# A change to a kernel

A Trainium2 kernel in raw Bass. Each change is traced through the code before it is run; then its result is given, and at the end why.

## The inputs

From the reference program:

~~~python
kernel_name = 'mk_flamingo_gated_d4_seqx_r8_74ab02'
~~~

The reference program's inputs, by name, type and shape:

~~~text
x: float32 [32, 128, 128]
ctx_2048: float32 [32, 128, 256]
itok_Bx1_68_817: int32 [32, 1]
mask_BxS2_fk1: float32 [32, 128]
mask_BxS2_if0: int32 [32, 128]
g_xattn: float32 [4]
g_ffn: float32 [4]
L0_xattn_W_src: float32 [256, 256]
L0_xattn_b_src: float32 [256]
L0_xattn_W_tgt: float32 [128, 128]
L0_xattn_b_tgt: float32 [128]
L0_xattn_W_out: float32 [128, 256]
L0_xattn_b_out: float32 [128]
L0_ffn_W_gate: float32 [128, 8]
L0_ffn_b_gate: float32 [8]
L0_ffn_W1: float32 [8, 128, 128]
L0_ffn_b1: float32 [8, 128]
L0_ffn_W2: float32 [8, 128, 128]
L0_ffn_b2: float32 [8, 128]
L1_xattn_W_in: float32 [128, 128]
L1_xattn_b_in: float32 [128]
L1_xattn_g_res: float32 [128]
L1_xattn_g_init: float32 [256]
L1_ffn_router_w: float32 [128, 16]
L1_ffn_wg_r: float32 [16, 128, 32]
L1_ffn_wu_r: float32 [16, 128, 32]
L1_ffn_wd_r: float32 [16, 32, 128]
L1_ffn_wg_s: float32 [2, 128, 64]
L1_ffn_wu_s: float32 [2, 128, 64]
L1_ffn_wd_s: float32 [2, 64, 128]
L2_xattn_Wq: float32 [128, 1024]
L2_xattn_Wkv: float32 [256, 2048]
L2_xattn_null_kv: float32 [2, 64]
L2_xattn_Wout: float32 [1024, 128]
L2_xattn_ln_scale: float32 [128]
L2_xattn_ln_bias: float32 [128]
L2_ffn_attention_mask: float32 [4, 1, 512, 512]
L2_ffn_position_ids: int32 [4, 512]
L2_ffn_router_w: float32 [128, 1]
L2_ffn_router_b: float32 [1]
L2_ffn_wq: float32 [128, 128]
L2_ffn_wk: float32 [128, 128]
L2_ffn_wv: float32 [128, 128]
L2_ffn_wo: float32 [128, 128]
L2_ffn_w1: float32 [128, 512]
L2_ffn_w2: float32 [512, 128]
L2_ffn_ln1: float32 [128]
L2_ffn_ln2: float32 [128]
L3_xattn_b: float32 [128]
L3_ffn_W_exp: float32 [128, 512]
L3_ffn_b_exp: float32 [512]
L3_ffn_up_weights: float32 [9, 256, 2, 2]
L3_ffn_up_bias: float32 [512]
L3_ffn_down_weights: float32 [9, 256, 2, 2]
L3_ffn_W_con: float32 [512, 128]
L3_ffn_b_con: float32 [128]
L3_ffn_down_bias: float32 [128]
~~~

## The kernel

This version passes the check below. Parts that the changes do not touch are left out, as marked.

~~~python
from contextlib import ExitStack
import concourse.bass as bass
from concourse import mybir
F32 = mybir.dt.float32
BF16 = mybir.dt.bfloat16
I32 = mybir.dt.int32
U32 = mybir.dt.uint32
ALU = mybir.AluOpType
ACT = mybir.ActivationFunctionType
AX = mybir.AxisListType
P = 128
NB = 32
D = 128
# ... lines 14 to 22 left out
SEL = 16
# ... lines 24 to 26 left out
def bc(ap, shape):
    return ap.broadcast_to(shape)
def setup_block(nc, K, A):
    with ExitStack() as c:
        def sb(name, shape, dt=F32):
            return c.enter_context(nc.sbuf_tensor(name, shape, dt))
        def sem(name):
            return c.enter_context(nc.semaphore(name))
        gates = sb("gates", [P, 8])
        mask32 = sb("mask32", [NB, P])
        len32i = sb("len32i", [NB, 1], I32)
# ... lines 38 to 44 stand in the diff
        upto = sb("upto", [P, P])
        iota_row = sb("iota_row", [P, P])
# ... lines 47 to 57 left out
        with nc.Block() as block:
            @block.sync
            def _(sp):
                sp.dma_start(gates[:, 0:4], bc(A["g_xattn"].rearrange("(o g) -> o g", o=1), [P, 4])).then_inc(small_loaded, 16)
                sp.dma_start(gates[:, 4:8], bc(A["g_ffn"].rearrange("(o g) -> o g", o=1), [P, 4])).then_inc(small_loaded, 16)
                sp.dma_start(mask32[:, :], A["mask_BxS2_fk1"]).then_inc(small_loaded, 16)
                sp.dma_start(len32i[:, :], A["itok_Bx1_68_817"]).then_inc(small_loaded, 16)
                sp.dma_start(iota32[:, :], bc(A["c_iota"], [NB, P])).then_inc(small_loaded, 16)
                sp.dma_start(kb32[:, :], bc(A["L3_xattn_b"].rearrange("(o k) -> o k", o=1), [NB, P])).then_inc(small_loaded, 16)
                sp.dma_start(lens_i[:, :], A["lensT"]).then_inc(lens_loaded, 16)
                sp.dma_start(upto[:, :], A["c_upto"]).then_inc(lens_loaded, 16)
                sp.dma_start(iota_row[:, :], bc(A["c_iota"], [P, P])).then_inc(lens_loaded, 16)
                xv = A["x"].rearrange("b t f -> t b f")
# ... lines 71 to 78 left out
            def _(v):
                n = [0]
                def link(ins):
                    n[0] += 1
                    ins.then_inc(chain, 1)
                    v.wait_ge(chain, n[0])
                nc.vector.memset(K.ones_row[:, :], 1.0)
                nc.vector.memset(K.ones_bf[:, :], 1.0)
                nc.vector.memset(K.ones_f[:, :], 1.0)
                nc.vector.memset(K.neg_half[:, :], -0.5)
                v.wait_ge(small_loaded, 96)
# ... lines 90 to 101 stand in the diff
                link(nc.vector.tensor_scalar(ends[:, :], K.J[:, 0, 0:NB], -1.0, None, ALU.add))
                link(nc.vector.tensor_scalar(wrap[:, :], ends[:, :], 0.0, float(P), ALU.is_lt, ALU.mult))
# ... lines 104 to 114 left out
                link(nc.vector.tensor_scalar(K.plug[:, :], K.plug[:, :], float(P - 1), None, ALU.min))
            @block.tensor
            def _(pe):
# ... lines 118 to 120 left out
                for b in range(NB):
                    m = nc.tensor.matmul(K.J[:, 1, b:b + 1], ends_hot[:, b, :], K.ones_bf[:, 0:1], start=True, stop=True)
# ... lines 123 to 125 left out
def ln_statistics(nc, K, v, chain):
# ... lines 127 to 129 left out
    nc.vector.tensor_tensor(K.mean[:, :], even_mean, odd_mean, ALU.add).then_inc(chain, 1)
    nc.vector.tensor_tensor(a[:, :], even_mean, odd_mean, ALU.subtract).then_inc(chain, 1)
    nc.vector.tensor_tensor(b2[:, :], even_m2, odd_m2, ALU.add).then_inc(chain, 1)
    v.wait_ge(chain, 3)
    nc.vector.tensor_scalar(K.mean[:, :], K.mean[:, :], 0.5, None, ALU.mult).then_inc(chain, 1)
# ... lines 135 to 140 left out
class Attention:
# ... lines 142 to 159 left out
        def sem(name):
            return c.enter_context(nc.semaphore(f"{tag}_{name}"))
        self.scores_ready = sem("scores_ready")
        self.max_ready = sem("max_ready")
# ... lines 164 to 172 left out
        self.ln_chain = sem("ln_chain")
# ... lines 174 to 200 left out
    def wait_bank(self, pe, it, kind, k):
# ... lines 202 to 205 left out
        for back in range(i - 2, i - n - 2, -2):
            ahead0, (kind0, k0) = self.j_steps[back % n]
            turn = it + (ahead0 - own_ahead - (1 if back < 0 else 0))
# ... lines 209 to 221 left out
    def sb(name, shape, dt=F32):
        return c.enter_context(nc.sbuf_tensor(f"{tag}_{name}", shape, dt))
    B = Buffers()
    B.shift = sb("shift", [P, 2, 4])
# ... lines 226 to 238 left out
        m = nc.tensor.transpose(K.T[:, s, h * P:(h + 1) * P], B.exp[:, s, h, :], K.w["ident"][:, :])
# ... lines 240 to 249 left out
def dve_shift(nc, K, v, a, B, it, k, g, scale, clamp=False):
    u = a.unit(it, k, g)
    s = (a.groups * k + g) % 2
    scores = K.S[:, s, :].rearrange("p (h k) -> p h k", h=4)
# ... lines 254 to 261 left out
def act_exp(nc, K, act, a, B, it, k, g, scale, null=False):
# ... lines 263 to 291 left out
    for own in (slice(0, G4), slice(G4, NB)):
# ... lines 293 to 295 left out
    own = bass.ds(b, 1)
# ... lines 297 to 307 left out
def layer0_attention(nc, K, A):
    H, HD = 8, 16
    HALF = H // 2
    C = 32
    scale = float(HD) ** -0.5
    with ExitStack() as c:
        def sb(name, shape, dt=F32):
            return c.enter_context(nc.sbuf_tensor(f"l0_{name}", shape, dt))
        def sem(name):
            return c.enter_context(nc.semaphore(f"l0_{name}"))
        ctxT = sb("ctxT", [P, 4, 2, P])
        mask_bc = sb("mask_bc", [P, NB, P])
        neg_rows = sb("neg_rows", [P, NB * P], BF16)
        head4 = sb("head4", [P, HALF])
# ... lines 322 to 324 left out
        xn = sb("xn", [P, 2, D])
        xnT = sb("xnT", [P, 5, P])
        qT = sb("qT", [P, 2, P])
        kT = sb("kT", [P, 2, P])
        kz = sb("kz", [P, 2, HALF, P])
        vx = sb("vx", [P, 3, H, C])
        top = sb("top", [P, 2, H])
# ... lines 332 to 343 left out
        constants_set = sem("constants_set")
        bias_summed = sem("bias_summed")
        bias_ready = sem("bias_ready")
        ln_chain = sem("ln_chain")
# ... lines 348 to 353 left out
        keys_ready = sem("keys_ready")
# ... lines 355 to 358 left out
        scores_ready = sem("scores_ready")
        max_ready = sem("max_ready")
# ... lines 361 to 374 left out
        with nc.Block() as block:
# ... lines 376 to 399 left out
            def _(pe):
                ident = K.w["ident"]
                pe.wait_ge(K.w_loaded[0], K.w_count[0])
                def turn_x(b):
                    pe.wait_ge(xn_ready, b + 1)
                    need(pe, v_copied, b)
                    need(pe, x_done, b - 4)
                    nc.tensor.transpose(K.J[:, 0, 0:P], xn[:, b % 2, :], ident[:, :]).then_inc(x_turned, 1)
# ... lines 408 to 413 left out
                def values(b):
                    pe.wait_ge(xT_copied, b + 1)
                    for j in range(2):
                        m = nc.tensor.matmul(K.J[:, 0, 0:P], ctxT[:, b % 4, j, :], K.w["w_src"][:, j, D:2 * D], start=(j == 0), stop=(j == 1))
                    m.then_inc(v_ready, 1)
# ... lines 419 to 422 left out
                def score(b):
# ... lines 424 to 433 left out
                    m.then_inc(scores_ready, 1)
                def turn(b):
                    pe.wait_ge(exp_ready, b + 1)
                    need(pe, turned_copied, b)
                    for h in range(H):
                        m = nc.tensor.transpose(K.T[:, h // 4, (h % 4) * P:(h % 4 + 1) * P], exp[:, b % 2, h, :], ident[:, :])
                    m.then_inc(turned, 1)
                def attend(b):
                    pe.wait_ge(turned_copied, b + 1)
                    pe.wait_ge(v_copied, b + 1)
                    need(pe, upd_copied, b - 1)
                    for h in range(H):
                        g, j = divmod(h, 4)
                        m = nc.tensor.matmul(K.O[C * j:C * j + C, b % 2, g * P:(g + 1) * P], vx[:, b % 3, h, :], expT[:, h, :],
                                             start=True, stop=True)
                    m.then_inc(summed, 1)
                def turn_sums(b):
                    pe.wait_ge(sums_copied, b + 1)
                    for g in range(2):
                        m = nc.tensor.transpose(K.O[:, b % 2, 2 * P + g * P:2 * P + (g + 1) * P], sums[:, g, :], ident[:, :])
                    m.then_inc(sums_turned, 1)
                def turn_update(b):
                    pe.wait_ge(upd_ready, b + 1)
                    nc.tensor.transpose(K.O[:, b % 2, 0:P], upd[:, b % 2, :], ident[:, :]).then_inc(upd_turned, 1)
# ... lines 458 to 463 left out
                pe.wait_ge(constants_set, 3)
                nc.tensor.matmul(K.O[:, 0, 0:P], b_v_all[:, :], K.w["w_out0"][:, 1, :], start=True, stop=False)
                nc.tensor.matmul(K.O[:, 0, 0:P], K.ones_row[0:1, :], K.w["b_out0"][0:1, :], start=False, stop=True).then_inc(bias_summed, 1)
                turn_x(0)
                keys(0)
                values(0)
# ... lines 470 to 472 left out
                for b in range(NB + 3):
# ... lines 474 to 484 stand in the diff
                        query(b + 1)
                    if b > 2:
# ... lines 487 to 494 stand in the diff
                ln_statistics(nc, K, v, ln_chain)
                nc.vector.memset(vx[:, :, :, HD + 1:C], 0.0)
                nc.vector.memset(vx[:, :, :, HD:HD + 1], 1.0).then_inc(constants_set, 1)
                v.wait_ge(K.w_loaded[0], K.w_count[0])
                nc.vector.tensor_reduce(head4[:, :], K.w["head16"][:, :].rearrange("p (e l) -> p l e", e=2), AX.X, ALU.add)\
                    .then_inc(constants_set, 1)
                v.wait_ge(b_v_loaded, 16)
                nc.vector.tensor_scalar(b_v_all[:, :], K.ones_f[:, :], b_v[:, 0:1], None, ALU.mult).then_inc(constants_set, 1)
                v.wait_ge(K.gates_ready, 1)
                v.wait_ge(bias_summed, 1)
                nc.vector.tensor_scalar(gate_bias[:, :], K.O[:, 0, 0:P], K.tg[:, 0:1], None, ALU.mult).then_inc(bias_ready, 1)
                grid = K.S[:, :, :].rearrange("p a (h k) -> p (a h) k", k=P)
                def copy_query(b):
# ... lines 508 to 510 left out
                    nc.vector.scalar_tensor_tensor(out=qT[:, b % 2, :], in0=K.J[:, 1, 0:P], scalar=K.w["b_tgt"][:, 0:1],
                                                   in1=mask_bc[:, b, :], op0=ALU.add, op1=ALU.mult).then_inc(q_copied, 1)
                def largest(b):
                    v.wait_ge(scores_ready, b + 1)
                    nc.vector.tensor_reduce(top[:, b % 2, :], grid, AX.X, ALU.max).then_inc(max_ready, 1)
                def shift(b):
                    s = b % 2
                    v.wait_ge(max_ready, b + 1)
                    nc.vector.tensor_tensor(exp[:, s, :, :], grid, bc(top[:, s, :].unsqueeze(2), [P, H, P]), ALU.subtract)\
                        .then_inc(shifted, 1)
                def divide(b):
                    strips = K.O[:, b % 2, 2 * P:4 * P].rearrange("p (h c) -> p h c", c=C)
                    v.wait_ge(sums_turned, b + 1)
                    nc.vector.reciprocal(rec[:, :].unsqueeze(2), strips[:, :, HD:HD + 1]).then_inc(recip_ready, 1)
                    v.wait_ge(recip_ready, b + 1)
                    nc.vector.tensor_tensor(upd[:, b % 2, :].rearrange("p (h d) -> p h d", h=H), strips[:, :, 0:HD],
                                            bc(rec[:, :].unsqueeze(2), [P, H, HD]), ALU.mult).then_inc(upd_ready, 1)
# ... lines 528 to 532 left out
                def statistics(b):
                    v.wait_ge(x_done, b + 1)
                    nc.vector.bn_stats(K.st6[:, b, :], K.x[:, b, :])
# ... lines 536 to 538 left out
                    nc.vector.bn_stats(K.st6c[:, b, :], K.ctx[:, b, :])
                copy_query(0)
# ... lines 541 to 550 stand in the diff
                        finish(b - 3)
                        statistics(b - 3)
                        context_statistics(b - 3)
            @block.scalar
            def _(act):
                act.wait_ge(constants_set, 1)
                def copy_x(b):
                    act.wait_ge(x_turned, b + 1)
                    nc.scalar.copy(xnT[:, b % 5, :], K.J[:, 0, 0:P]).then_inc(xT_copied, 1)
                def copy_keys(b):
                    act.wait_ge(k_ready, b + 1)
                    need(act, keys_ready, b - 1)
                    nc.scalar.activation(kT[:, b % 2, :], K.J[:, 1, 0:P], ACT.Identity, bias=K.w["b_srck"][:, 0:1]).then_inc(k_copied, 1)
                def copy_values(b):
                    act.wait_ge(v_ready, b + 1)
                    nc.scalar.copy(vx[:, b % 3, :, 0:HD], K.J[:, 0, 0:P].rearrange("p (h d) -> p h d", h=H)).then_inc(v_copied, 1)
                def exponent(b):
                    act.wait_ge(shifted, b + 1)
                    nc.scalar.activation(exp[:, b % 2, :, :], exp[:, b % 2, :, :], ACT.Exp, scale=scale).then_inc(exp_ready, 1)
                def copy_turned(b):
                    act.wait_ge(turned, b + 1)
                    nc.scalar.copy(expT[:, :, :], K.T[:, :, :].rearrange("p a (h k) -> p (a h) k", k=P)).then_inc(turned_copied, 1)
                def copy_sums(b):
                    act.wait_ge(summed, b + 1)
                    nc.scalar.copy(sums[:, :, :], K.O[:, b % 2, 0:2 * P].rearrange("p (g t) -> p g t", g=2)).then_inc(sums_copied, 1)
# ... lines 576 to 594 stand in the diff
                        copy_update(b - 2)
            @block.gpsimd
            def _(pool):
                pool.wait_ge(ln_chain, 7)
                def rstd(own):
                    nc.gpsimd.tensor_tensor(K.rstd[:, own], K.var[:, own], K.neg_half[:, own], ALU.pow).then_inc(rstd_ready, 1)
                def normalise(b):
                    pool.wait_ge(rstd_ready, 1 if b < G4 else 2)
                    need(pool, x_turned, b - 1)
                    nc.gpsimd.tensor_scalar(xn[:, b % 2, :], K.x[:, b, :], K.mean[:, b:b + 1], K.rstd[:, b:b + 1],
                                            ALU.subtract, ALU.mult).then_inc(xn_ready, 1)
                def mask_keys(b):
                    pool.wait_ge(k_copied, b + 1)
                    need(pool, scores_ready, b - 1)
                    nc.gpsimd.tensor_tensor(kz[:, b % 2, :, :], bc(kT[:, b % 2, :].unsqueeze(1), [P, HALF, P]),
                                            bc(head4[:, :].unsqueeze(2), [P, HALF, P]), ALU.mult).then_inc(keys_ready, 1)
# ... lines 611 to 613 left out
                rstd(slice(0, G4))
                normalise(0)
                normalise(1)
                pool.wait_ge(constants_set, 2)
# ... lines 618 to 675 left out
def middle_layers(nc, K, A):
    import math
    import numpy as np
    E = EXPERTS0
    R = EXPERTS1
# ... lines 681 to 688 left out
    with ExitStack() as c:
        def sb(name, shape, dt=F32):
            return c.enter_context(nc.sbuf_tensor(f"m_{name}", shape, dt))
        def sem(name):
            return c.enter_context(nc.semaphore(f"m_{name}"))
        xn = sb("xn", [P, G4, D])
        xnT = sb("xnT", [P, 3, G4 * P])
        score = sb("score", [P, G4, E])
        top = top2_buffers(sb, E)
# ... lines 698 to 702 left out
        ln_chain = sem("ln_chain")
# ... lines 704 to 706 left out
        xn_turned = sem("xn_turned")
# ... lines 708 to 832 left out
        with nc.Block() as block:
# ... lines 834 to 923 left out
            def _(pe):
                ident = K.w["ident"]
# ... lines 926 to 1228 left out
            def _(v):
# ... lines 1230 to 1243 left out
                def largest(t):
                    v.wait_ge(gate_ready, t + 1)
                    need(v, weight_ready, t)
                    nc.vector.tensor_tensor(score[:, :, :], K.J[:, 0, 0:G4 * E].rearrange("p (j e) -> p j e", j=G4),
                                            bc(K.w["b_gate"][:, :].unsqueeze(1), [P, G4, E]), ALU.add).then_inc(scored, 1)
                    v.wait_ge(scored, t + 1)
                    for j in range(G4):
                        m = nc.vector.max(top["value"][:, j, :], score[:, j, :])
                    m.then_inc(picked, 1)
# ... lines 1253 to 1259 left out
                def match(t):
                    v.wait_ge(placed, t + 1)
                    grid = [P, G4, 2, E]
# ... lines 1263 to 1298 left out
                def link(n, ins):
                    ins.then_inc(square_chain, 1)
                    v.wait_ge(square_chain, n)
# ... lines 1302 to 1315 left out
                    nc.vector.tensor_tensor(hot[:, :, :], bc(K.w["ident"][:, :].unsqueeze(1), [P, G4, P]),
                                            bc(K.plug[:, turn_of(t)].unsqueeze(2), [P, G4, P]), ALU.mult).then_inc(hot_ready, 1)
# ... lines 1318 to 1388 left out
                def match1(t):
                    grid = [P, G4, 2, R]
# ... lines 1391 to 1410 left out
                def statistics(t):
                    v.wait_ge(x1_done, t + 1)
                    v.wait_ge(mid_moments_ready, t + 1)
                    for j in range(G4):
                        nc.vector.bn_stats(K.st6[:, G4 * t + j, :], K.x[:, G4 * t + j, :])
# ... lines 1416 to 1518 left out
def layer2_attention(nc, K, A):
    H, HD, NT = 16, 64, 8
    UNITS = 2 * NB
    HALF = NT // 2
    scale = float(HD) ** -0.5
    with ExitStack() as c:
        def sb(name, shape, dt=F32):
            return c.enter_context(nc.sbuf_tensor(f"l2_{name}", shape, dt))
        def sem(name):
            return c.enter_context(nc.semaphore(f"l2_{name}"))
        ctxT = sb("ctxT", [P, 4, 2, P])
        xn = sb("xn", [P, 2, D])
        xnT = sb("xnT", [P, 2, P])
        qT = sb("qT", [P, 2, NT, P])
        kT = sb("kT", [P, 2, NT, P])
# ... lines 1534 to 1537 left out
        top = sb("top", [P, 2, NT])
# ... lines 1539 to 1556 left out
        ln_chain = sem("ln_chain")
# ... lines 1558 to 1567 left out
        scores_ready = sem("scores_ready")
        max_ready = sem("max_ready")
# ... lines 1570 to 1592 left out
        with nc.Block() as block:
# ... lines 1594 to 1612 left out
            def _(pe):
                pe.wait_ge(K.w_loaded[4], K.w_count[4])
                ident = K.w["ident"]
# ... lines 1616 to 1628 left out
                def values(b, i):
# ... lines 1630 to 1640 left out
                def turn_x(b):
                    pe.wait_ge(xn_ready, b + 1)
                    pe.wait_ge(k_copied, 2 * b + 2)
                    nc.tensor.transpose(K.J[:, 1, 0:P], xn[:, b % 2, :], ident[:, :]).then_inc(x_turned, 1)
# ... lines 1645 to 1664 left out
                def turn(b, i):
                    u = 2 * b + i
                    pe.wait_ge(weighed, u + 1)
                    need(pe, turned_copied, u)
                    for n in range(NT):
                        m = nc.tensor.transpose(K.T[:, n // HALF, (n % HALF) * P:(n % HALF + 1) * P], exp[:, u % 2, n, 0:P], ident[:, :])
                    m.then_inc(turned, 1)
                def attend(b, i):
# ... lines 1673 to 1728 left out
            def _(v):
# ... lines 1730 to 1735 left out
                def shift(b, i):
                    u = 2 * b + i
                    s = u % 2
                    grid = K.S[:, :, :].rearrange("p a (h k) -> p (a h) k", k=P)
# ... lines 1740 to 1756 left out
                def copy_values(b, i):
                    t = HALF * i
                    v.wait_ge(v_ready, 2 * b + i + 1)
                    nc.vector.tensor_tensor(vals[:, b % 2, t:t + HALF, :].rearrange("p t (e d) -> p (t e) d", e=2),
                                            K.J[:, 0, :].rearrange("p (h d) -> p h d", d=HD),
                                            bc(K.w["nullv_row"][:, :].unsqueeze(1), [P, 2 * HALF, HD]), ALU.subtract)\
                        .then_inc(v_copied, 1)
# ... lines 1764 to 1850 left out
            def _(act):
# ... lines 1852 to 1854 left out
                def copy_keys(b, i):
                    act.wait_ge(k_ready, 2 * b + i + 1)
                    nc.scalar.activation(kT[:, b % 2, HALF * i:HALF * i + HALF, :], tiles(K.J[:, i, :]), ACT.Identity,
                                         bias=neg_nullk[:, 0:1]).then_inc(k_copied, 1)
                def copy_x(b):
                    act.wait_ge(x_turned, b + 1)
                    nc.scalar.copy(xnT[:, b % 2, :], K.J[:, 1, 0:P]).then_inc(xT_copied, 1)
# ... lines 1862 to 1864 left out
                def exponent(b, i):
                    u = 2 * b + i
                    act.wait_ge(shifted, u + 1)
                    nc.scalar.activation(exp[:, u % 2, :, :], exp[:, u % 2, :, :], ACT.Exp, scale=scale).then_inc(exp_ready, 1)
# ... lines 1869 to 1871 left out
                def copy_attended(b, i):
                    act.wait_ge(summed, 2 * b + i + 1)
                    nc.scalar.activation(attnT[:, b % 2, HALF * i:HALF * i + HALF, :], tiles(K.O[:, i, :]), ACT.Identity,
                                         bias=K.w["nullv"][:, 0:1]).then_inc(attn_copied, 1)
# ... lines 1876 to 1902 left out
            def _(pool):
# ... lines 1904 to 1906 left out
                def rstd(own):
# ... lines 1908 to 1963 left out
def layer2_ffn(nc, K, A):
    NG, GB = 4, 8
    H, HD = 16, 8
# ... lines 1967 to 1975 left out
    with ExitStack() as c:
        def sb(name, shape, dt=F32):
            return c.enter_context(nc.sbuf_tensor(f"f2_{name}", shape, dt))
        def sem(name):
            return c.enter_context(nc.semaphore(f"f2_{name}"))
# ... lines 1981 to 1986 left out
        top = sb("top", [NB, SEL])
# ... lines 1988 to 2014 left out
        kT = sb("kT", [P, NB * SEL])
        kz = sb("kz", [P, H, NB * SEL])
# ... lines 2017 to 2027 left out
        event = {name: sem(name) for name in (
            "variances", "router", "places", "angles", "table", "folded", "selected", "rows_kept", "ms1", "cleared",
            "mask_ready", "roped", "blocked_v", "shifted", "probabilities", "ms2", "x1n", "result", "kept_scales", "masked_k", "repeated",
            "rstd", "rs1", "rs2",
            "sines", "half_kept", "xsT", "selT2", "qkv_scaled", "qT2", "kT", "exp", "probT", "attnT", "x1nT", "x_kept",
            "router_turned", "places_spread", "gathered", "half_masked", "sel_turned", "rows_turned",
            "projected", "masked", "v_spread", "q_turned", "k_turned", "scores", "prob_turned",
# ... lines 2035 to 2039 left out
        qkv_banks = (K.T[:, 0, :], K.T[:, 1, :], K.O[:, 0, :], K.O[:, 1, :])
        v_banks = qkv_banks
        back_banks = (K.T[:, 0, :], K.T[:, 1, :], K.J[:, 0, :], K.J[:, 1, :], K.S[:, 0, :], K.S[:, 1, :], K.O[:, 0, :], K.O[:, 1, :])
        by_group = lambda ap: ap.rearrange("p (g t) -> p g t", g=NG)
        by_parity = lambda ap, par: ap.rearrange("p (i two) s -> p two i s", two=2)[:, par, :, :]
        with nc.Block() as block:
            @block.sync
            def _(sp):
# ... lines 2048 to 2058 stand in the diff
                ident = K.w["ident"]
                start_counts(pe, [h_ready])
# ... lines 2061 to 2063 left out
                nc.tensor.transpose(K.S[0:NB, 0, 0:P], wr[:, :], ident[:, :]).then_inc(event["router_turned"], 1)
# ... lines 2065 to 2246 left out
                nc.gpsimd.tensor_tensor(K.rstd[:, own], K.var[:, own], K.neg_half[:, own], ALU.pow).then_inc(event["rstd"], 1)
# ... lines 2248 to 2255 left out
                def link(ins):
                    n[0] += 1
                    ins.then_inc(chain, 1)
                    v.wait_ge(chain, n[0])
# ... lines 2260 to 2418 left out
def layer3_attention(nc, K, A):
    H, HD = 16, 8
    UNITS = 2 * NB
    C = 32
    with ExitStack() as c:
        def sb(name, shape, dt=F32):
# ... lines 2425 to 2436 stand in the diff
        sums = sb("sums", [P, 4, P])
        rec = sb("rec", [P, 2, H])
        upd = sb("upd", [P, 2, D])
# ... lines 2440 to 2446 stand in the diff
        xn_turned = sem("xn_turned")
        query_ready = sem("query_ready")
        scores_ready = sem("scores_ready")
        max_ready = sem("max_ready")
# ... lines 2451 to 2461 left out
        def scores(u):
            return K.S if u % 2 == 0 else K.J
# ... lines 2464 to 2481 stand in the diff
                        pe.wait_ge(query_ready, b + 1)
# ... lines 2483 to 2495 stand in the diff
                    need(pe, turned_copied, u)
                    for i in range(8):
                        m = nc.tensor.transpose(K.T[:, i // 4, (i % 4) * P:(i % 4 + 1) * P], exp[:, u % 2, i, :], ident[:, :])
                    m.then_inc(turned, 1)
                def values(u):
# ... lines 2501 to 2505 left out
                    for i in range(8):
                        r, j = 2 * h + i // 4, i % 4
                        m = nc.tensor.matmul(K.O[C * j:C * j + C, 0, r * P:(r + 1) * P], vx[:, b % 2, 4 * r + j, :],
                                             expT[:, u % 2, i, :], start=True, stop=True)
                    m.then_inc(summed, 1)
                def turn_sums(b):
                    pe.wait_ge(sums_copied, b + 1)
                    pe.wait_ge(query_ready, min(b + 4, NB))
                    need(pe, normed, b)
                    for r in range(4):
                        m = nc.tensor.transpose(K.O[:, 1, r * P:(r + 1) * P], sums[:, r, :], ident[:, :])
                    m.then_inc(sums_turned, 1)
                turn_x(0)
                score(0)
                turn_x(1)
                score(1)
                for u in range(UNITS):
# ... lines 2523 to 2549 stand in the diff
                        .then_inc(shifted, 1)
                def norm(b):
                    s = b % 2
                    grid = K.O[:, 1, :].rearrange("p (h c) -> p h c", c=C)
                    v.wait_ge(sums_turned, b + 1)
                    nc.vector.reciprocal(rec[:, s, :].unsqueeze(2), grid[:, :, HD:HD + 1]).then_inc(recip_ready, 1)
                    v.wait_ge(recip_ready, b + 1)
                    need(v, x_done, b - 1)
                    nc.vector.tensor_tensor(upd[:, s, :].rearrange("p (h d) -> p h d", h=H), grid[:, :, 0:HD],
                                            bc(rec[:, s, :].unsqueeze(2), [P, H, HD]), ALU.mult).then_inc(normed, 1)
# ... lines 2560 to 2574 stand in the diff
            @block.scalar
            def _(act):
# ... lines 2577 to 2583 stand in the diff
                def copy_turned(u):
                    act.wait_ge(turned, u + 1)
                    need(act, summed, u - 1)
                    nc.scalar.copy(expT[:, u % 2, :, :], K.T[:, :, :].rearrange("p a (h k) -> p (a h) k", k=P)).then_inc(turned_copied, 1)
                def copy_sums(b):
                    act.wait_ge(summed, 2 * b + 2)
                    need(act, sums_turned, b)
                    nc.scalar.copy(sums[:, :, :], K.O[:, 0, :].rearrange("p (r t) -> p r t", r=4)).then_inc(sums_copied, 1)
                copy_query(0)
                copy_query(1)
                exponent(0)
                for u in range(UNITS):
# ... lines 2596 to 2623 stand in the diff
                                            K.tg[:, 3:4], None, ALU.mult).then_inc(values_ready, 1)
                def add(b):
                    pool.wait_ge(normed, b + 1)
                    nc.gpsimd.tensor_tensor(K.x[:, b, :], K.x[:, b, :], upd[:, b % 2, :], ALU.add).then_inc(x_done, 1)
# ... lines 2628 to 2633 stand in the diff
                gated_values(0)
                for b in range(NB):
                    if b % G4 == 0 and b + G4 < NB:
                        rstd(b // G4 + 1)
# ... lines 2638 to 2646 left out
def layer3_ffn(nc, K, A, out):
    CH = 4
    with ExitStack() as c:
        def sb(name, shape, dt=F32):
            return c.enter_context(nc.sbuf_tensor(f"f3_{name}", shape, dt))
        def sem(name):
            return c.enter_context(nc.semaphore(f"f3_{name}"))
        xn = sb("xn", [P, G4, D])
# ... lines 2655 to 2659 left out
        ln_chain = sem("ln_chain")
# ... lines 2661 to 2673 left out
        with nc.Block() as block:
# ... lines 2675 to 2690 left out
            def _(pe):
# ... lines 2692 to 2703 left out
                        m = nc.tensor.transpose(K.T[:, 0, j * P:(j + 1) * P], xn[:, j, :], K.w["ident"][:, :])
# ... lines 2705 to 2711 left out
                def turn(it, s, last):
# ... lines 2713 to 2741 left out
            def _(v):
# ... lines 2743 to 2755 left out
                def turn(it, s, last):
                    if not last:
                        normalise4(nc, K, v, it + 1, xn, xn_ready, xn_used)
                        copy_rows(it + 1, 1 - s)
                    v.wait_ge(y_ready, done(CH * (it + 1)))
                    v.wait_ge(x_biased, 1 + it)
                    xs = K.x[:, bass.ds(G4 * it, G4), :]
                    nc.vector.scalar_tensor_tensor(out=xs, in0=K.J[:, s, :].rearrange("p (j d) -> p j d", j=G4),
                                                   scalar=K.tg[:, 7:8], in1=xs, op0=ALU.mult, op1=ALU.add).then_inc(x_done, 1)
# ... lines 2765 to 2836 left out
def program(nc, A, out):
    with ExitStack() as c:
        def sb(name, shape, dt=F32):
            return c.enter_context(nc.sbuf_tensor(name, shape, dt))
        def ps(name):
            return c.enter_context(nc.psum_tensor(name, [P, 2, 512], F32))
        def sem(name):
            return c.enter_context(nc.semaphore(name))
        early = ExitStack()
        short_lived = {name for group in WEIGHTS[:5] for name, *_ in group} - {"ident"}
        shapes = {name: shape for group in WEIGHTS for name, shape, *_ in group}
        weights = {name: sb("w_" + name, shape) for name, shape in shapes.items() if name not in short_lived}
        K = Buffers()
        K.ctx, K.ctx_loaded = sb("ctx", [P, NB, DC]), [sem(f"context_loaded{i}") for i in range(TURNS4)]
        K.x, K.st6 = sb("x", [P, NB, D]), sb("st6", [P, NB, 6])
        K.plug = sb("plug", [P, NB])
        K.st6c = sb("st6c", [P, NB, 6])
        K.mean, K.var, K.rstd = sb("mean", [P, NB]), sb("var", [P, NB]), sb("rstd", [P, NB])
        K.lna, K.lnb = sb("lna", [P, NB]), sb("lnb", [P, NB])
# ... lines 2856 to 2862 stand in the diff
        K.w_count = [16 * len(w) for w in WEIGHTS]
        weights.update({name: early.enter_context(nc.sbuf_tensor("w_" + name, shapes[name], F32)) for name in shapes
                        if name in short_lived})
        K.w = weights
        def load_weights(engine, i):
            for name, shape, source, order, spread in WEIGHTS[i]:
                src = A[source] if not order else A[source].rearrange(order, p=P)
# ... lines 2870 to 2872 left out
                engine.dma_start(dst[tuple(slice(None) for _ in shape)], src).then_inc(K.w_loaded[i], 16)
        K.load_weights = load_weights
        setup_block(nc, K, A)
        layer0_attention(nc, K, A)
        clear_semaphores(nc)
        middle_layers(nc, K, A)
# ... lines 2879 to 2885 stand in the diff
def laid_out(inputs):
    import numpy as np
# ... lines 2888 to 2892 left out
    d["ctxT"] = ctx.transpose(0, 2, 1)
# ... lines 2894 to 2949 left out
    row = np.arange(P)
    own = (row[:, None] // SEL == row[None, :] // SEL) & (row[None, :] % SEL != SEL - 1)
# ... lines 2952 to 2958 left out
def kernel(**inputs):
# ... lines 2960 to 2963 left out
    arrays, A = {}, {}
    for name, a in laid_out(inputs).items():
        arrays[f"in_{name}"] = a
        A[name] = nc.dram_tensor(f"in_{name}", a.shape, _mybir.dt.from_np(a.dtype), kind="ExternalInput").ap()
# ... lines 2968 to 2971 left out
~~~

## The check

Each version is built for the chip and then run in the instruction-level simulator with its race detector on. The run must end, and the outputs must be finite and agree with the reference within bounds. A version can fail by a data race, a semaphore race, a deadlock, NaN or inf, wrong values, a read of memory that it has not written, or a refusal by the build. The simulator fills memory that was never written with NaN and refuses most reads of bytes that still belong to an earlier tile.

## Change 1, to the kernel above

~~~diff
--- before.py
+++ after.py
@@ -38,7 +38,6 @@
         len32 = sb("len32", [NB, 1])
         iota32 = sb("iota32", [NB, P])
         kb32 = sb("kb32", [NB, P])
-        sum32 = sb("sum32", [NB, P])
         rest32 = sb("rest32", [NB, P])
         lens_i = sb("lens_i", [P, NB], I32)
         lens = sb("lens", [P, NB])
@@ -90,12 +89,7 @@
                 nc.vector.tensor_scalar(K.neg32[:, :], mask32[:, :], 0.0, -BIG, ALU.is_equal, ALU.mult)
                 link(nc.vector.tensor_copy(len32[:, :], len32i[:, :]))
                 link(nc.vector.tensor_scalar(rest32[:, :], iota32[:, :], len32[:, 0:1], -1e12, ALU.is_ge, ALU.mult))
-                link(nc.vector.tensor_tensor(sum32[:, :], kb32[:, :], rest32[:, :], ALU.add))
-                link(nc.vector.tensor_copy(K.part32[:, 0, :], sum32[:, :]))
-                link(nc.vector.tensor_tensor(rest32[:, :], sum32[:, :], K.part32[:, 0, :], ALU.subtract))
-                link(nc.vector.tensor_copy(K.part32[:, 1, :], rest32[:, :]))
-                link(nc.vector.tensor_tensor(sum32[:, :], rest32[:, :], K.part32[:, 1, :], ALU.subtract))
-                link(nc.vector.tensor_copy(K.part32[:, 2, :], sum32[:, :]))
+                link(nc.vector.tensor_tensor(K.bias32[:, :], kb32[:, :], rest32[:, :], ALU.add))
                 v.wait_ge(lens_loaded, 48)
                 nc.vector.tensor_copy(lens[:, :], lens_i[:, :]).then_inc(lens_ready, 1)
                 v.wait_ge(counted, 1)
@@ -474,11 +468,13 @@
                     if b < NB:
                         score(b)
                     if 1 < b < NB + 2:
-                        turn_sums(b - 2)
+                        attend(b - 2)
                     if b + 1 < NB:
                         turn_x(b + 1)
                         keys(b + 1)
                         values(b + 1)
+                    if 1 < b < NB + 2:
+                        turn_sums(b - 2)
                     if 0 < b <= NB:
                         turn(b - 1)
                     if b + 1 < NB:
@@ -487,8 +483,6 @@
                         project(b - 3)
                     if 1 < b < NB + 2:
                         turn_update(b - 2)
-                    if 0 < b <= NB:
-                        attend(b - 1)
             @block.vector
             def _(v):
                 nc.vector.memset(neg_rows[:, :], 0.0).then_inc(cleared, 1)
@@ -541,10 +535,9 @@
                 for b in range(NB + 3):
                     if b < NB:
                         largest(b)
+                        shift(b)
                     if 1 < b < NB + 2:
                         divide(b - 2)
-                    if b < NB:
-                        shift(b)
                     if b + 1 < NB:
                         copy_query(b + 1)
                     if b > 2:
@@ -576,19 +569,18 @@
                 def copy_update(b):
                     act.wait_ge(upd_turned, b + 1)
                     nc.scalar.copy(updT[:, b % 2, :], K.O[:, b % 2, 0:P]).then_inc(upd_copied, 1)
+                copy_x(0)
+                copy_keys(0)
+                copy_values(0)
                 for b in range(NB + 2):
-                    if b == 0:
-                        copy_x(0)
-                        copy_keys(0)
-                        copy_values(0)
                     if b > 1:
                         copy_sums(b - 2)
-                    if 0 < b <= NB:
-                        exponent(b - 1)
                     if b + 1 < NB:
                         copy_x(b + 1)
                         copy_keys(b + 1)
                         copy_values(b + 1)
+                    if b < NB:
+                        exponent(b)
                     if 0 < b <= NB:
                         copy_turned(b - 1)
                     if b > 1:
@@ -2048,11 +2040,6 @@
                 sp.dma_start(pos_i[:, :], A["posT"]).then_inc(loaded, 16)
                 sp.dma_start(maskr[:, :, :], A["L2_ffn_attention_mask"].rearrange("b o q k -> q (b o) k")[0:P, :, 0:P])\
                     .then_inc(loaded, 16)
-                for r in range(4):
-                    for i in range(3):
-                        row = 32 * r + i
-                        sp.dma_start(K.kbias_rows[row:row + 1, :].rearrange("o (b k) -> o b k", b=NB), K.part32[:, i, :])\
-                            .then_inc(K.kbias_moved, 16)
                 sp.wait_ge(loaded, 32)
             @block.tensor
             def _(pe):
@@ -2425,12 +2412,12 @@
             return c.enter_context(nc.sbuf_tensor(f"l3_{name}", shape, dt))
         def sem(name):
             return c.enter_context(nc.semaphore(f"l3_{name}"))
-        kT = sb("kT", [P, 4, P])
-        kz = sb("kz", [P, 2, 4, P])
+        kT = sb("kT", [P, 4, 2, P])
+        kz = sb("kz", [P, 2, 2, 4, P])
         head4 = sb("head4", [P, 4])
         vx = sb("vx", [P, 2, H, C])
-        xn = sb("xn", [P, 2, D])
-        qT = sb("qT", [P, 2, P])
+        xn = sb("xn", [P, 2, 4, 64])
+        qT = sb("qT", [P, 2, 2, P])
         top = sb("top", [P, 2, 8])
         exp = sb("exp", [P, 2, 8, P])
         expT = sb("expT", [P, 2, 8, P])
@@ -2440,7 +2427,9 @@
         ln_chain = sem("ln_chain")
         rstd_ready = sem("rstd_ready")
         keys_loaded = [sem(f"keys_loaded{k}") for k in range(4)]
+        rows_cleared = sem("rows_cleared")
         constants_set = sem("constants_set")
+        heads_scaled = sem("heads_scaled")
         keys_ready = sem("keys_ready")
         values_ready = sem("values_ready")
         xn_ready = sem("xn_ready")
@@ -2464,18 +2453,23 @@
         with nc.Block() as block:
             @block.sync
             def _(sp):
+                channels = A["ctxT"].rearrange("b (c h e i) t -> c e i b h t", h=2, e=2, i=32)
+                sp.wait_ge(rows_cleared, 1)
                 for b in range(NB):
                     need(sp, scores_ready, 2 * (b - 3))
-                    sp.dma_start(kT[:, b % 4, :], A["ctxT"].rearrange("b (c p) t -> p b c t", p=P)[:, b, 0, :])\
-                        .then_inc(keys_loaded[b % 4], 16)
+                    for e in range(2):
+                        sp.dma_start(kT[64 * e:64 * e + 32, b % 4, :, :], channels[0, e, :, b, :, :]).then_inc(keys_loaded[b % 4], 16)
+                        sp.dma_start(kT[64 * e + 32:64 * e + 33, b % 4, :, :], bc(K.bias32[b:b + 1, :].unsqueeze(1), [1, 2, P]))\
+                            .then_inc(keys_loaded[b % 4], 16)
             @block.tensor
             def _(pe):
-                pe.wait_ge(K.kbias_moved, 16 * 12)
                 ident = K.w["ident"]
                 def turn_x(b):
                     pe.wait_ge(xn_ready, b + 1)
                     need(pe, normed, b - 3)
-                    nc.tensor.transpose(K.O[:, 1, 0:P], xn[:, b % 2, :], ident[:, :]).then_inc(xn_turned, 1)
+                    for h in range(2):
+                        m = nc.tensor.transpose(K.O[:, 1, h * P:(h + 1) * P], xn[:, b % 2, 2 * h:2 * h + 2, :], ident[:, :])
+                    m.then_inc(xn_turned, 1)
                 def score(u):
                     b, h = divmod(u, 2)
                     if h == 0:
@@ -2483,13 +2477,9 @@
                         pe.wait_ge(keys_ready, b + 1)
                     need(pe, shifted, u - 1)
                     bank = scores(u)
-                    for r in (2 * h, 2 * h + 1):
-                        own = slice(32 * r, 32 * r + 32)
-                        nc.tensor.matmul(bank[:, r % 2, :], qT[own, b % 2, :], kz[own, b % 2, :, :], start=True, stop=False)
-                    for r in (2 * h, 2 * h + 1):
-                        own = slice(32 * r, 32 * r + 3)
-                        bias = bc(K.kbias_rows[own, b * P:(b + 1) * P].unsqueeze(1), [3, 4, P])
-                        m = nc.tensor.matmul(bank[:, r % 2, :], K.ones_bf[own, :], bias, start=False, stop=True)
+                    for e in range(2):
+                        own = slice(64 * e, 64 * e + 33)
+                        m = nc.tensor.matmul(bank[:, e, :], qT[own, b % 2, h, :], kz[own, b % 2, h, :, :], start=True, stop=True)
                     m.then_inc(scores_ready, 1)
                 def turn(u):
                     pe.wait_ge(exp_ready, u + 1)
@@ -2523,27 +2513,42 @@
                     b, h = divmod(u, 2)
                     if u + 2 < UNITS:
                         score(u + 2)
-                    if h == 0 and b + 2 < NB:
-                        turn_x(b + 2)
-                    if h == 1 and b > 0:
-                        turn_sums(b - 1)
-                    turn(u)
-                    if u > 0:
+                    if h == 0:
+                        if u > 0:
+                            values(u - 1)
+                        if b + 2 < NB:
+                            turn_x(b + 2)
+                        turn(u)
+                    else:
+                        if b > 0:
+                            turn_sums(b - 1)
+                        turn(u)
                         values(u - 1)
                 values(UNITS - 1)
                 turn_sums(NB - 1)
             @block.vector
             def _(v):
+                nc.vector.memset(kT[:, :, :, :], 0.0).then_inc(rows_cleared, 1)
+                ln_statistics(nc, K, v, ln_chain)
+                nc.vector.memset(xn[:, :, :, 32:64], 0.0).then_inc(constants_set, 1)
                 nc.vector.memset(vx[:, :, :, HD + 1:C], 0.0).then_inc(constants_set, 1)
                 nc.vector.memset(vx[:, :, :, HD:HD + 1], 1.0).then_inc(constants_set, 1)
                 nc.vector.tensor_reduce(head4[:, :], K.w["head8"][:, :].rearrange("p (r l) -> p l r", r=4), AX.X, ALU.add)\
                     .then_inc(constants_set, 1)
-                ln_statistics(nc, K, v, ln_chain)
+                v.wait_ge(constants_set, 4)
+                nc.vector.memset(xn[:, :, :, 32:33], 1.0).then_inc(heads_scaled, 1)
+                nc.vector.tensor_scalar(head4[:, :], head4[:, :], float(HD) ** -0.5, None, ALU.mult).then_inc(heads_scaled, 1)
+                v.wait_ge(heads_scaled, 2)
+                for e in range(2):
+                    nc.vector.memset(head4[64 * e + 32:64 * e + 33, :], 1.0).then_inc(heads_scaled, 1)
+                def grid_of(u):
+                    return scores(u)[:, :, :].rearrange("p a (h k) -> p (a h) k", k=P)
+                def largest(u):
+                    v.wait_ge(scores_ready, u + 1)
+                    nc.vector.tensor_reduce(top[:, u % 2, :], grid_of(u), AX.X, ALU.max).then_inc(max_ready, 1)
                 def shift(u):
                     s = u % 2
-                    grid = scores(u)[:, :, :].rearrange("p a (h k) -> p (a h) k", k=P)
-                    v.wait_ge(scores_ready, u + 1)
-                    nc.vector.tensor_reduce(top[:, s, :], grid, AX.X, ALU.max).then_inc(max_ready, 1)
+                    grid = grid_of(u)
                     v.wait_ge(max_ready, u + 1)
                     need(v, turned, u - 1)
                     nc.vector.tensor_tensor(exp[:, s, :, :], grid, bc(top[:, s, :].unsqueeze(2), [P, 8, P]), ALU.subtract)\
@@ -2560,15 +2565,20 @@
                 def statistics(b):
                     v.wait_ge(x_done, b + 1)
                     nc.vector.bn_stats(K.st6[:, b, :], K.x[:, b, :])
+                largest(0)
                 shift(0)
                 for u in range(UNITS):
                     b, h = divmod(u, 2)
                     if u + 1 < UNITS:
+                        largest(u + 1)
+                    if h == 0 and b > 1:
+                        norm(b - 2)
+                        if b > 2:
+                            statistics(b - 3)
+                    if u + 1 < UNITS:
                         shift(u + 1)
-                    if h == 1 and b > 0:
-                        norm(b - 1)
-                        if b > 1:
-                            statistics(b - 2)
+                norm(NB - 2)
+                statistics(NB - 3)
                 norm(NB - 1)
                 statistics(NB - 2)
                 statistics(NB - 1)
@@ -2577,7 +2587,7 @@
                 def copy_query(b):
                     act.wait_ge(xn_turned, b + 1)
                     need(act, scores_ready, 2 * (b - 1))
-                    nc.scalar.mul(qT[:, b % 2, :], K.O[:, 1, 0:P], float(HD) ** -0.5).then_inc(query_ready, 1)
+                    nc.scalar.copy(qT[:, b % 2, :, :], K.O[:, 1, 0:2 * P].rearrange("p (h t) -> p h t", h=2)).then_inc(query_ready, 1)
                 def exponent(u):
                     act.wait_ge(shifted, u + 1)
                     nc.scalar.activation(exp[:, u % 2, :, :], exp[:, u % 2, :, :], ACT.Exp).then_inc(exp_ready, 1)
@@ -2596,28 +2606,29 @@
                     b, h = divmod(u, 2)
                     if u + 1 < UNITS:
                         exponent(u + 1)
+                    if h == 0 and b > 0:
+                        copy_sums(b - 1)
                     if h == 0 and b + 2 < NB:
                         copy_query(b + 2)
                     copy_turned(u)
-                    if h == 0 and b > 0:
-                        copy_sums(b - 1)
                 copy_sums(NB - 1)
             @block.gpsimd
             def _(pool):
-                pool.wait_ge(constants_set, 3)
                 def rstd(t):
                     own = slice(G4 * t, G4 * t + G4)
                     nc.gpsimd.tensor_tensor(K.rstd[:, own], K.var[:, own], K.neg_half[:, own], ALU.pow).then_inc(rstd_ready, 1)
                 def normalise(b):
                     pool.wait_ge(rstd_ready, b // G4 + 1)
                     need(pool, xn_turned, b - 1)
-                    nc.gpsimd.tensor_scalar(xn[:, b % 2, :], K.x[:, b, :], K.mean[:, b:b + 1], K.rstd[:, b:b + 1],
+                    nc.gpsimd.tensor_scalar(xn[:, b % 2, :, 0:32], K.x[:, b, :].rearrange("p (g i) -> p g i", g=4), K.mean[:, b:b + 1], K.rstd[:, b:b + 1],
                                             ALU.subtract, ALU.mult).then_inc(xn_ready, 1)
                 def keys(b):
-                    pool.wait_ge(keys_loaded[b % 4], 16 * (b // 4) + 16)
+                    pool.wait_ge(keys_loaded[b % 4], 64 * (b // 4) + 64)
                     need(pool, scores_ready, 2 * (b - 1))
-                    nc.gpsimd.tensor_tensor(kz[:, b % 2, :, :], bc(kT[:, b % 4, :].unsqueeze(1), [P, 4, P]),
-                                            bc(head4[:, :].unsqueeze(2), [P, 4, P]), ALU.mult).then_inc(keys_ready, 1)
+                    for h in range(2):
+                        m = nc.gpsimd.tensor_tensor(kz[:, b % 2, h, :, :], bc(kT[:, b % 4, h, :].unsqueeze(1), [P, 4, P]),
+                                                    bc(head4[:, :].unsqueeze(2), [P, 4, P]), ALU.mult)
+                    m.then_inc(keys_ready, 1)
                 def gated_values(b):
                     need(pool, summed, 2 * (b - 1))
                     nc.gpsimd.tensor_scalar(vx[:, b % 2, :, 0:HD], K.ctx[:, b, D:DC].rearrange("p (h d) -> p h d", h=H),
@@ -2628,6 +2639,8 @@
                 pool.wait_ge(ln_chain, 7)
                 rstd(0)
                 normalise(0)
+                pool.wait_ge(constants_set, 4)
+                pool.wait_ge(heads_scaled, 4)
                 keys(0)
                 normalise(1)
                 keys(1)
@@ -2856,7 +2869,7 @@
         K.moments, K.logits = sb("moments", [P, NB, 2]), sb("logits", [P, NB])
         K.tg, K.neg_half = sb("tg", [P, 8]), sb("neg_half", [P, NB])
         K.ones_row, K.ones_bf, K.ones_f = sb("ones_row", [1, P]), sb("ones_bf", [P, P], BF16), sb("ones_f", [P, P])
-        K.neg32, K.part32 = sb("neg32", [NB, P], BF16), sb("part32", [NB, 3, P], BF16)
+        K.neg32, K.bias32 = sb("neg32", [NB, P], BF16), sb("bias32", [NB, P])
         K.S, K.T, K.O, K.J = ps("S"), ps("T"), ps("O"), ps("J")
         K.gates_ready = sem("gates_ready")
         K.w_loaded = [sem(f"weights{i}_loaded") for i in range(len(WEIGHTS))]
@@ -2879,7 +2892,6 @@
         layer2_attention(nc, K, A)
         early.close()
         clear_semaphores(nc)
-        K.kbias_rows, K.kbias_moved = sb("kbias_rows", [P, NB * P], BF16), sem("kbias_moved")
         layer2_ffn(nc, K, A)
         layer3_attention(nc, K, A)
         layer3_ffn(nc, K, A, out)
~~~

### Trace

1. Hunks in order.
 - Setup: `sum32` and the bf16 split into `K.part32` go; `K.bias32` is written in fp32.
 - Layer 0 PE: `attend` moves from the end of trip b-1 to trip b, and `turn_sums` moves later.
 - Layer 0 DVE: `shift(b)` comes before `divide(b-2)`. ACT: `exponent(b)` runs one trip earlier.
 - Layer 2 FFN: the 12 `kbias_rows` DMAs go.
 - Layer 3: `kT`, `kz`, `xn`, `qT` are reshaped, with new semaphores `rows_cleared` and `heads_scaled`. There are four DMAs per b, transposes per half, and 33-row score matmuls. DVE preparation, the `largest`/`shift` split, the ACT order and the pool waits change.
 - Program: `bias32` replaces `part32`; `kbias_rows` and `kbias_moved` go.

2. Setup. `link(tensor_tensor(K.bias32, kb32, rest32))` follows the linked write of `rest32`. `bias32` is [32,128] fp32. Its only new reader is the layer 3 DMA, several blocks later. The waits on `kbias_moved` (16*12) go together with their increments. Closed.

3. Layer 0, `vx` (3 slots). Does `copy_values(b+1)` overwrite the slot that the delayed `attend(b-2)` reads? At b=4 it writes slot 5%3=2, and attend(2) reads slot 2. `copy_values(5)` waits `v_ready` 6, from `values(5)`, which is issued on PE after `attend(2)`. The Trainium skill's TensorE page says matmuls start and complete in program order, so the slot is free. Closed.

4. Layer 0, `expT` (1 slot). `copy_turned(b-1)` waits `turned` >= b. `turn(b-1)` comes after `attend(b-2)` on PE in the same trip, so the old contents have been used. `sums`: `copy_sums(b-2)` waits `attend(b-2)`, which follows `turn_sums(b-3)` on PE. `exp`: shift(b) waits score(b), which follows turn(b-2). O bank b%2: attend(b-2) needs `upd_copied` b-3, the copy of item b-4, which had the same bank. All close.

5. Layer 0 deadlock, trip b=5. PE: score(5), attend(3) waits `turned_copied` 4, supplied by ACT in trip 4. turn_x(6), keys and values follow. turn_sums(3) waits `sums_copied` 4, at the head of ACT trip 5, supplied by attend(3). turn(4) waits `exp_ready` 5, from ACT trip 4. DVE: largest(5) and shift(5) need only score(5). First trip: score(0) precedes turn_x(1), and exponent(0) comes after copy_values(1). Last trips: b=33 does attend(31) and its sums. No cycle shows.

6. Layer 3 data layout. `channels` gives channel 64h+32e+i on partition 64e+i, half h. `xn[:, b%2, 2h:2h+2, :]` transposes to partition 64e+i with group 2h+e. They match. Row 64e+32 holds the bias in `kT`, and must hold 1 in `head4` and in `qT`. `qT` gets that 1 from `xn[..., 32:33]`. The contraction covers rows 64e..64e+32, starting at 0 and 64. The two matmuls write different banks. A copy replaces the scaling, which moved into `head4`. Values agree, provided the ones are in place.

7. Layer 3 `kT` DMAs. SP waits `rows_cleared` 1 after the whole memset. Each b posts 4*16=64; pool waits 64*(b//4)+64: 64 for b=0, 128 for b=4. The b=4 DMAs wait `scores_ready` 2, so score(0) and score(1), and keys(0) before them, are done. No later increments can fill an earlier wait. Closed.

8. Layer 3 loops, b=3. PE u=6: score(8) needs `shifted` 7, from DVE trip 5. values(5) waits `turned_copied` 6, from ACT trip 5. turn_x(5) needs `normed` 2, norm(1), in DVE trip 6 after largest(7); score(7) was issued at PE trip 5. norm(1) needs `sums_turned` 2 from PE trip 5. ACT u=6: exponent(7) waits shift(7) in DVE trip 6, copy_sums(2) waits values(5), then copy_query(5). PE u=7: turn_sums(2) waits `query_ready` 6, which is copy_query(5). No cycle. The tail does norm(30), statistics(29), norm(31). It closes.

9. Layer 3 start: who orders the new columns of `xn` before their first read? The writers are on DVE, after `ln_statistics(nc, K, v, ln_chain)`: `memset(xn[:, :, :, 32:64], 0.0).then_inc(constants_set, 1)`, and, after `v.wait_ge(constants_set, 4)`, `memset(xn[:, :, :, 32:33], 1.0).then_inc(heads_scaled, 1)`. The first reader is PE `turn_x(0)`, which transposes `xn[:, 0, 0:2, :]`, all 64 columns per group. Its waits are `pe.wait_ge(xn_ready, 1)` and `need(pe, normed, -3)`.

10. What does `xn_ready` 1 imply? Pool now runs `pool.wait_ge(ln_chain, 7)`, `rstd(0)`, `normalise(0)`, and only then `pool.wait_ge(constants_set, 4)` and `pool.wait_ge(heads_scaled, 4)`. The old leading `pool.wait_ge(constants_set, 3)` is removed. `ln_chain` is incremented by `ln_statistics`, before either memset in DVE order. `normalise(0)` writes only columns 0:32. So `xn_ready` carries no knowledge of either memset.

11. Does anything else stop PE? The removed `kbias_moved` wait is not replaced, and `turn_x(0)` is the first call. `keys_ready`, which does come after `heads_scaled` 4, is waited only in `score(0)`, after `turn_x(0)`. For b=1 that wait precedes `turn_x(1)`, so slot 1 is covered. Slot 0 is not.

12. Is it only theoretical? After `ln_chain` 7, DVE must do the 256-element memset, two `vx` memsets (2*16*23 elements and 32 elements), the reduce, a wait, then the ones memset. Pool does a 4-column pow and a 128-element normalise. The transpose may well read before the 1s land, losing block 0's bias, or even before the zeros. Either way the read and the DVE writes are unordered.

13. The `head4` writes are ordered: `heads_scaled` 2 is waited before the row memsets, and pool waits 4. The one-partition memsets start at 32 and 96. Layer 3 buffers grow by 2+4+1+1 KiB and `kbias_rows` returns 8 KiB, so space is level.

14. Layer 0, the DMA counts, the layer 3 loops and space close. The remaining fault is certain in the ordering: `turn_x(0)` reads `xn[:, 0, :, 32:64]` with nothing ordering it after the DVE memsets. The race detector should report it; a lost bias or NaN would be later symptoms.

Verdict before the run: it fails with a data race (chance of passing: 7 in 100).

### Result

The version failed with a data race.

~~~text
RaceCondition: Single-core race (core 0)
READ(l3_xn) without proper synchronization with prior op WRITE(l3_xn) which is DVE instruction #2001, but this READ is only synchronized with DVE instructions through #2000.
Prior Instruction I-16486 : DVE Memset wait:S[l3_ln_chain]>=7 out=[dt.float32@l3_xn_set+32:[[512, 128], [64, 8], [1, 32]]] mode=Const constant=0  update:S[l3_constants_set]++1
Current Instruction I-14595 :  PE Matmult wait:S[l3_xn_ready]>=1 out=[dt.float32@O_set+512:[[1024, 128], [1, 128]]] in=[dt.float32@w_ident_set:[[128, 128], [1, 128]], dt.float32@l3_xn_set:[[512, 128], [1, 128]]] start_tensor_calc=True stop_tensor_calc=True is_transpose=True tile_size=(128, 128) tile_position=(0, 0) 
~~~

## Trying a fix

Steps 9 to 11 found this. DVE #2001 is the zero memset of `l3_xn` columns 32:64; the PE transpose of `turn_x(0)` waits only on `l3_xn_ready` 1. `normalise(0)` must come after Pool's `heads_scaled` 4 wait, which covers both `xn` memsets.

~~~diff
--- before.py
+++ after.py
@@ -2639,7 +2639,7 @@
                 pool.wait_ge(ln_chain, 7)
                 rstd(0)
-                normalise(0)
                 pool.wait_ge(constants_set, 4)
                 pool.wait_ge(heads_scaled, 4)
+                normalise(0)
                 keys(0)
                 normalise(1)
~~~

`xn_ready` 1 now follows `heads_scaled` 4, so `turn_x(0)` is ordered after the zeros and the ones. The DVE preparation waits on nothing that Pool's `normalise(0)` supplies, so no cycle arises, and no count or buffer changes. The main risk is a later fault in layer 3 that the race hid, such as a wrong value or an ordering in left-out lines; the printed loops and layouts recount cleanly. Chance of passing: 85 in 100.

The patched version passed the check.

The pass, in the simulator and not on a chip, shows that the moved `normalise(0)` closes the race and that the check meets no second fault behind it. The try's "must" is too strict: a PE wait for `heads_scaled` 4 before `turn_x(0)` would also have ordered the read after both memsets. The patch cures: every line of the change stays. It gives up the overlap of `normalise(0)` with the DVE preparation, and also holds it behind the `head4` writes, which the transposes do not read. Slot 1 needed no mending, since `keys_ready` already covered it.

## Why change 1 failed

The architecture page of the Trainium skill gives the rule: engines run in parallel and synchronize only through semaphores. Before the change `normalise` filled the whole of each `xn` slot, so `xn_ready` covered all that the transpose read; with two writers `xn_ready` 1 covered one. A chip could therefore transpose old bytes or the zeros from column 32 of a group in place of the ones, giving block 0 a wrong or lost bias or NaN; columns 33:64 land on rows that the score matmuls do not read.

The trace in hindsight. The forecast before the run was right: the version failed with the predicted data race. Step 10 decided it, and steps 9 and 11 supplied the reader and the missing PE wait; all three hold. Step 8's wait of `values(5)` on `turned_copied` 6 rests on left-out lines. The patched version's pass shows that deadlock, layout, DMA counts and space raised no failure in the check.

To carry over. When a change gives a buffer a second writer on another engine, such as one of constant columns, check that the reader's waits order it after that writer as well, especially before the first use of each slot and where the filler's old leading wait has moved later.
